# A change to a kernel

A Trainium2 kernel in raw Bass for eight cores. Each change is traced through the code before it is run; then its result is given, and at the end why.

## The inputs

From the reference program:

~~~python
kernel_name = 'mk_prb_d1_jaxref_2048_974eb0'
def setup_inputs(seed: int = 0):
    np.random.seed(seed)
    _w = jnp.asarray
    def _L0_attn_setup():
        import jax, jax.numpy as jnp
        import numpy as np
        NUM_HEADS = 16
        WINDOW = 128
        PERSIST = 16
        key = jax.random.key(seed)
        ks = jax.random.split(key, 6)
        B, S, D, L = (2, 2048, 2048, 512)
        sd = 1.0 / np.sqrt(D)
        sl = 1.0 / np.sqrt(L)
        return {'x': jax.random.normal(ks[0], (B, S, D), dtype=jnp.float32), 'Wq': jax.random.normal(ks[1], (D, D), dtype=jnp.float32) * sd, 'Wkv': jax.random.normal(ks[2], (D, L), dtype=jnp.float32) * sd, 'Wk': jax.random.normal(ks[3], (L, D), dtype=jnp.float32) * sl, 'Wv': jax.random.normal(ks[4], (L, D), dtype=jnp.float32) * sl, 'Wo': jax.random.normal(ks[5], (D, D), dtype=jnp.float32) * sd}
    _L0_attn_in = _L0_attn_setup()
    def _L0_ffn_setup():
        import jax, jax.numpy as jnp
        import numpy as np
        B, S, D, DFF = (4, 4096, 2048, 8192)
        CAPACITY_FACTOR = 0.5
        K = int(CAPACITY_FACTOR * S)
        key = jax.random.key(seed)
        ks = jax.random.split(key, 5)
        hidden_states = jax.random.normal(ks[0], (B, S, D), dtype=jnp.float32)
        router_weight = jax.random.normal(ks[1], (D,), dtype=jnp.float32) * 0.02
        router_bias = jnp.zeros((1,), dtype=jnp.float32)
        w1 = jax.random.normal(ks[2], (D, DFF), dtype=jnp.float32) * (1.0 / np.sqrt(D))
        b1 = jnp.zeros((DFF,), dtype=jnp.float32)
        w2 = jax.random.normal(ks[3], (DFF, D), dtype=jnp.float32) * (1.0 / np.sqrt(DFF))
        b2 = jnp.zeros((D,), dtype=jnp.float32)
        return {'hidden_states': hidden_states, 'router_weight': router_weight, 'router_bias': router_bias, 'w1': w1, 'b1': b1, 'w2': w2, 'b2': b2}
    _L0_ffn_in = _L0_ffn_setup()
    _d = {
        "L0_attn_x": _L0_attn_in["x"],
        "L0_attn_Wq": _L0_attn_in["Wq"],
        "L0_attn_Wkv": _L0_attn_in["Wkv"],
        "L0_attn_Wk": _L0_attn_in["Wk"],
        "L0_attn_Wv": _L0_attn_in["Wv"],
        "L0_attn_Wo": _L0_attn_in["Wo"],
        "L0_ffn_router_weight": _L0_ffn_in["router_weight"],
        "L0_ffn_router_bias": _L0_ffn_in["router_bias"],
        "L0_ffn_w1": _L0_ffn_in["w1"],
        "L0_ffn_b1": _L0_ffn_in["b1"],
        "L0_ffn_w2": _L0_ffn_in["w2"],
        "L0_ffn_b2": _L0_ffn_in["b2"],
    }
    _x0 = _d["L0_attn_x"]
    _d["L0_attn_x"] = jax.random.normal(jax.random.fold_in(jax.random.key(seed), 1), (16, 2048, 2048), dtype=_x0.dtype)
    del _x0
    return _d
~~~

## The kernel

This version passes the check below. Parts that the changes do not touch are left out, as marked.

~~~python
import numpy as np
import ml_dtypes
import concourse.bass as bass
import concourse.mybir as mybir
from concourse.bass_utils import run_bass_kernel_spmd
F32 = mybir.dt.float32
BF16 = mybir.dt.bfloat16
F16 = mybir.dt.float16
AF = mybir.ActivationFunctionType
ALU = mybir.AluOpType
AX = mybir.AxisListType
BF = ml_dtypes.bfloat16
NCORES = 8
BPC = 2
S = 2048
Dm = 2048
DFF = 8192
L = 512
H = 16
HD = 128
PER = 16
BLK = 512
NB = BPC * S // BLK
BPB = S // BLK
NS = BLK // 128
NIT = NS * H
N_IT = NB * NIT
FB = 1024
NFB = BPC * S // FB
FS = FB // 128
NT = BPC * S // 128
SCALE = float(1.0 / np.sqrt(HD))
BIG = 1.0e30
EPS = 1e-5
RT = 8
RS = 12
KS = 6
RB = 6
G_Q, G_KV, G_H = 0, 8, 10
N_GRP = 42
F1_ORDER = [5, 2, 3, 1, 4, 6, 7]
F1_AT = {m: i + 1 for i, m in enumerate(F1_ORDER)}
F1_BANK = {5: 0, 2: 1, 3: 2, 1: 3, 4: 4, 6: 2, 7: 0}
WS_ID = {5: 0, 2: 1, 6: 2, 7: 3, 1: 4}
W2_ID = {6: 0, 7: 1, 4: 2, 3: 3, 1: 4, 2: 5, 5: 6}
F2_ORDER = [4, 7, 3, 1, 6, 2, 5]
F2_USES = {4: 1, 7: 1, 3: 2, 1: 1, 6: 1, 2: 2, 5: 2}
NG = 4 * NFB
T_WK, T_WV, T_WO = 0, 4, 8
N_TILES = 24
def _build_masks():
    m = np.full((3, 128, 272), BIG, dtype=np.float32)
    r = np.arange(128)[:, None]
    j = np.arange(256)[None, :]
    m[0, :, :256][(j >= 128) & (j <= 128 + r)] = 0.0
    m[1, :, :256][(j <= 15) | ((j >= r + 1) & (j <= r + 128))] = 0.0
    m[2, :, :256][(j >= r + 1) & (j <= r + 128)] = 0.0
    m[2, :, 256:] = 0.0
    return m.astype(BF)
class First:
    def __init__(self):
        self.visits = []
        for pair, alone in (((0, 1), 9), ((2, 3), 3)):
            for tb in pair:
                self.visits += [(n, (tb,)) for n in range(alone)]
            self.visits += [(n, pair) for n in range(alone, N_GRP - 3)]
            for tb in pair:
                self.visits += [(n, (tb,)) for n in range(N_GRP - 3, N_GRP)]
        self.casts = [n not in [k for k, _ in self.visits[:v]]
                      for v, (n, _) in enumerate(self.visits)]
        self.pos = []
        self.begin, self.end = [], []
        for v, (n, tbs) in enumerate(self.visits):
            self.begin.append(len(self.pos))
            self.pos += [(v, n, tb) for tb in tbs]
            self.end.append(len(self.pos) - 1)
        self.first_of = {}
        self.final_of = {}
        for p, (v, n, tb) in enumerate(self.pos):
            self.first_of.setdefault(tb, p)
            self.final_of[tb] = p
        self.ln_at = {t: t - FS for t in range(FS, 2 * FS)}
        self.ln_at.update({t: 19 + 4 * (t - 2 * FS) for t in range(2 * FS, NT)})
        self.ln_tile = {p: t for t, p in self.ln_at.items()}
        self.ln_load = {}
        for t in range(FS + 6, NT):
            self.ln_load.setdefault(self.ln_at[t] - 3, []).append(t)
        self.w2_at = {72 + 3 * u: u for u in range(32)}
        self.owner = [("set", i) for i in range(3)]
        self.tr_slot, self.slot = {}, {}
        for t in range(FS):
            self.tr_slot[t] = len(self.owner)
            self.owner += [("gate", t), ("tr", t)]
        for p in range(len(self.pos)):
            self.slot[p] = len(self.owner)
            self.owner += [("f1", p, j) for j in range(5)]
            if p in self.ln_tile:
                t = self.ln_tile[p]
                self.tr_slot[t] = len(self.owner)
                self.owner += [("gate", t), ("tr", t)]
    def x_buffer(self, t):
        if t < FS:
            return t
        return (8, 9, 7, 4, 5, 6, 8, 9)[t - FS] if t < 2 * FS else 7
    def x_uses(self, t):
        return [i for i in range(t + 1) if self.x_buffer(i) == self.x_buffer(t)]
    def stored(self, v):
        return sum(self.casts[i] for i in range(v % 2, v + 1, 2))
    def q_stored(self, m):
        return max(p for p, (v, n, tb) in enumerate(self.pos) if tb == m // 2 and n < G_H)
class Second:
    def __init__(self):
        self.units = []
        self.index = {}
        self.ring = []
        self.ring_end = []
        self.ring_period = []
        self.first_tile = {}
        self.parts = {}
        self.nslots = {}
        self.evac = []
        self.n_evac = {"V": 0, "A": 0}
        for p in range(-1, NB + 1):
            self.period(p)
        self.slots = [(p, l) for p in range(-1, NB + 1) for l in range(self.nslots[p])]
        self.base = [(m, sl, pr) for m in range(NB - 1) for sl in range(4) for pr in range(2)]
        self.base += [(NB - 1, sl, pr) for pr in range(2) for sl in range(4)]
    def tiles(self, p, ids):
        n = len(self.ring)
        self.ring += ids
        self.ring_end += [None] * len(ids)
        self.ring_period += [p] * len(ids)
        return n
    def unit(self, key, engine, n):
        g = len(self.units)
        self.units.append(key)
        self.index[key] = g
        self.first_tile[g] = n
        self.n_evac[engine] += 1
        self.evac.append((engine, self.n_evac[engine]))
        return g
    def period(self, p):
        todo = []
        def out(m, subs):
            for sl in range(4):
                n = self.tiles(p, [T_WO + sl * 4 + r for r in range(4)])
                for s in subs:
                    g = self.unit(("wo", m, sl, s), "V", n)
                    todo.append((g, 0, 2))
                    todo.append((g, 1, 2))
                self.ring_end[n:n + 4] = [len(self.units)] * 4
        if 1 <= p < NB:
            out(p - 1, range(NS))
        if p + 1 < NB:
            for t in range(4):
                n = self.tiles(p, [T_WK + t])
                for j in range(4):
                    todo.append((self.unit(("k", p + 1, t * 4 + j), "A", n), 0, 1))
                self.ring_end[n] = len(self.units)
            for t in range(4):
                n = self.tiles(p, [T_WV + t])
                for s in range(NS):
                    todo.append((self.unit(("v", p + 1, t, s), "V", n), 0, 1))
                self.ring_end[n] = len(self.units)
        if p == NB - 1:
            out(p, (0, 1))
        if p == NB:
            out(p - 1, (2, 3))
        cost = {"wo": 8, "k": 4, "v": 4}
        if 0 <= p < NB:
            total = sum(cost[self.units[g][0]] for g, _, _ in todo)
            self.nslots[p] = NIT
            done = 0
            for part in todo:
                key = self.units[part[0]]
                c = cost[key[0]]
                first = 2 * H + 5 if key[:2] == ("wo", p) else 0
                begin = 2 * H if p == 0 else 0
                l = begin + int((done + c / 2) * (NIT - begin) / total)
                l = max(first, min(NIT - 1, l))
                self.parts.setdefault((p, l), []).append(part)
                done += c
        else:
            first = 0 if p < 0 else 4
            l = first - 1
            for part in todo:
                if part[1] == 0:
                    l += 1
                self.parts.setdefault((p, l), []).append(part)
            self.nslots[p] = l + 2
    def finished(self, slot):
        return [g for g, part, of in self.parts.get(slot, []) if part == of - 1]
def build():
    nc = bass.Bass("TRN2", target_bir_lowering=False)
    F = First()
    P = Second()
    U = P.index
    x_d = nc.dram_tensor("x", [BPC, S, Dm], F32, kind="ExternalInput").ap()
    wq_d = nc.dram_tensor("wq", [Dm, Dm], F32, kind="ExternalInput").ap()
    wkv_d = nc.dram_tensor("wkv", [Dm, L], F32, kind="ExternalInput").ap()
    wk_d = nc.dram_tensor("wk", [L, Dm], F32, kind="ExternalInput").ap()
    wv_d = nc.dram_tensor("wv", [L, Dm], F32, kind="ExternalInput").ap()
    wo_d = nc.dram_tensor("wo", [Dm, Dm], F32, kind="ExternalInput").ap()
    rw_d = nc.dram_tensor("rw", [Dm], F32, kind="ExternalInput").ap()
    rb_d = nc.dram_tensor("rb", [1], F32, kind="ExternalInput").ap()
    w1_d = nc.dram_tensor("w1", [Dm, DFF], F32, kind="ExternalInput").ap()
    b1_d = nc.dram_tensor("b1", [DFF], F32, kind="ExternalInput").ap()
    w2_d = nc.dram_tensor("w2", [DFF, Dm], F32, kind="ExternalInput").ap()
    b2_d = nc.dram_tensor("b2", [Dm], F32, kind="ExternalInput").ap()
    y_d = nc.dram_tensor("y", [BPC, S, Dm], F32, kind="ExternalOutput").ap()
    wt_d = nc.dram_tensor("wt", [N_TILES, 128, 4, 512], BF16).ap()
    w2s_d = nc.dram_tensor("w2s", [4, 7, 2, 2, 128, 4, 512], BF16).ap()
    xnT_d = nc.dram_tensor("xnT_d", [4, 128, 2, 4, 8, 128], F16).ap()
    h_d = nc.dram_tensor("h_d", [NFB, 32, 128, 2048], BF16).ap()
    q_d = nc.dram_tensor("q_d", [NFB, 128, H, 2, BLK], BF16).ap()
    kvl_d = nc.dram_tensor("kvl_d", [NFB, 128, 4, 2, BLK], BF16).ap()
    wr_d = nc.dram_tensor("wr_d", [N_GRP, 128, 2, 8, 256], BF16).ap()
    part_d = nc.dram_tensor("part_d", [NFB, 4, 128, FS, 512], F32).ap()
# ... lines 219 to 222 left out
    def att_source(t):
        if t < T_WV:
            w, r, c = wk_d, 0, t - T_WK
        elif t < T_WO:
            w, r, c = wv_d, 0, t - T_WV
        else:
            w, r, c = wo_d, (t - T_WO) % 4, (t - T_WO) // 4
        return w[r * 512:(r + 1) * 512,
                 c * 512:(c + 1) * 512].rearrange("(c p) n -> p c n", p=128)
    def group_source(n, half):
        if n < G_KV:
            w, c = wq_d, n
        elif n < G_H:
            w, c = wkv_d, n - G_KV
        else:
            w, c = w1_d, n - G_H
        return w[half * 1024:(half + 1) * 1024,
                 c * 256:(c + 1) * 256].rearrange("(c p) n -> p c n", p=128)
    _BASE = 16512
    def A(name, shape, dtype, offset):
        return nc.alloc_sbuf_tensor_at(name, shape, dtype, offset=_BASE + offset)
    id_bf = A("id_bf_sb", [128, 128], BF16, 0)
    id_h = A("id_h_sb", [128, 128], F16, 256)
# ... lines 246 to 251 left out
    b2row = A("b2row", [1, 4, 2, 256], BF16, 2752)
    s0c = A("s0c", [128, NT], F32, 6848)
    s1c = A("s1c", [128, NT], F32, 6976)
    rstd = A("rstd", [128, NT], F32, 7104)
    vareps = A("vareps", [128, NT], F32, 7232)
    mhalf = A("mhalf", [128, 1], F32, 7360)
    tgate = A("tgate", [128, NT], F32, 7392)
    gcol = A("gcol", [128, NT], F32, 7520)
    ngcol = A("ngcol", [128, NT], F32, 7648)
    bnst = [A("bnst%d" % j, [128, 24], F32, 7776 + 96 * j) for j in range(2)]
    mvar = [A("mvar%d" % j, [128, 2], F32, 7968 + 32 * j) for j in range(2)]
# ... lines 263 to 266 left out
    xT = [{m: A("xT%d_%d" % (m, j), [128, 4, 8, 128], F16, o_x[j] + 32768 + 8192 * i)
           for i, m in enumerate((6, 1, 4))} for j in range(2)]
    wraw = [A("wraw%d" % j, [128, 2, 8, 256], BF16, o_z + 114688 + 8192 * j) for j in range(2)]
    wsum = [A("wsum%d" % j, [128, 5, 8, 128], BF16, o_z + 131072 + 10240 * j)
# ... lines 271 to 289 left out
    id_f32 = A("id_f32_sb", [128, 128], F32, o_p + 768)
    ring = [A("ring%d" % j, [128, 4, 512], BF16, o_z + 4096 * j) for j in range(RT)]
    kvlatT = [A("kvlatT%d" % j, [128, 4, BLK], BF16, o_z + 32768 + 4096 * j) for j in range(2)]
    qT = [A("qT%d" % j, [128, H, BLK], BF16, o_z + 40960 + 16384 * j) for j in range(2)]
    kbuf = A("kbuf", [128, KS, H, 128], BF16, o_z + 81920)
    vper = [A("vper%d" % j, [128, Dm], BF16, o_z + 106496 + 4096 * j) for j in range(2)]
# ... lines 296 to 310 left out
    ps_f = [nc.alloc_psum_tensor("ps%d" % j, [128, 512], F32) for j in range(8)]
    ps_d, ps_s, ps_p, ps_o = ps_f[0:4], ps_f[4:6], ps_f[6], ps_f[7]
    def as_bf(ps):
        return ps[:].bitcast(BF16)
    def as_h(ps):
        return ps[:].bitcast(F16)
    def sem(name):
        return nc.alloc_semaphore(name)
# ... lines 319 to 328 left out
    l_w = [sem("l_w%d" % j) for j in range(2)]
    v_ws, t_f1, v_f1, a_f1 = sem("v_ws"), sem("t_f1"), sem("v_f1"), sem("a_f1")
    st_h = [sem("st_h%d" % j) for j in range(2)]
    l_w2, v_w2, a_w2 = sem("l_w2"), sem("v_w2"), sem("a_w2")
    st_w2, c_att = sem("st_w2"), sem("c_att")
    t_d, v_d, a_d = sem("t_d"), sem("v_d"), sem("a_d")
    l_ring = [sem("l_ring%d" % j) for j in range(RT)]
    l_q = [sem("l_q%d" % j) for j in range(2)]
    l_kvl = [sem("l_kvl%d" % j) for j in range(2)]
    l_base = [sem("l_base%d" % j) for j in range(RB)]
    st_part = [sem("st_part%d" % j) for j in range(RB)]
# ... lines 340 to 349 left out
    def x_rows(t):
        return x_d[t * 128 // S, t * 128 % S:t * 128 % S + 128, :]
    NPOS = len(F.pos)
    NV = len(F.visits)
    def f1_done(p, m):
        return 7 * p + F1_AT[m]
    A5, A2, A12, A21, A22, A11 = range(1, 7)
    V12, VY, V21, VU, V22, V11 = range(1, 7)
    def f1_event(p, i):
        return 6 * p + i
    def f1_bank(p, m):
        return ps_f[(F.slot[p] + F1_BANK[m]) % 8]
    def tr_bank(t, hf):
        return ps_f[(F.tr_slot[t] + hf) % 8]
    def wait_slot_free(e, slot):
        kind, *what = F.owner[slot]
# ... lines 366 to 377 left out
    def wait_bank_left(e, b):
        n = len(F.owner)
        wait_slot_free(e, max(i for i in range(n - 8, n) if i % 8 == b))
    def wait_results_stored(e, p):
        for j in range(2):
            e.wait_ge(st_h[j], 16 * len(range(j, p + 1, 2)))
    def wait_rows_loaded(e, t):
        e.wait_ge(l_x[F.x_buffer(t)], 16 * len(F.x_uses(t)))
    def wait_all_base_stored(e):
        for j in range(RB):
            e.wait_ge(st_part[j], 16 * len(range(j, len(P.base), RB)))
    evac_sem = {"V": v_d, "A": a_d}
    def wait_unit_evicted(e, g):
        engine, n = P.evac[g]
        e.wait_ge(evac_sem[engine], n)
    def wait_evicted(e, key):
        wait_unit_evicted(e, U[key])
    def wait_tile(e, n):
        e.wait_ge(l_ring[n % RT], 16 * (n // RT + 1))
    def f2_done(G, st, k):
        return 56 * G + 8 * st + k + 1
    def f2_added(G, st, k):
        uses = [F2_USES[m] for m in F2_ORDER]
        return 80 * G + 8 * sum(uses[:st]) + uses[st] * (k + 1)
    def f2_tile(G, st, D, ch):
        return 28 * G + 4 * st + 2 * D + ch
    S_AT = {7: 1, 1: 2, 6: 3, 2: 4, 5: 5}
    S_BUF = {7: 0, 1: 1, 6: 0, 2: 1, 5: 0}
    T_AT = {6: 1, 3: 2, 1: 3, 4: 4, 7: 5}
    WS_AT = {5: 1, 2: 1, 1: 2, 6: 3, 7: 3}
    B_ADD = [((1, 0), (1, 4), (1, 2)), ((0, 1), (1, 3), (1, 5)),
             ((0, 0), (2, 1), (2, 5)), ((1, 1), (2, 2), (3, 3))]
    def base_n(m, sl, s):
        return P.base.index((m, sl, s // 2))
    def slot_k(n):
        return n % KS
    def window(it):
        t = it // NIT % BPB * NS + it % NIT // H
        return t >= 1, t >= 2
    def columns(it):
        back, first = window(it)
        return slice(0 if back else 128, 272 if first else 256)
    def tensor_program(e):
        def setup():
            e.wait_ge(d_id, 48)
            e.wait_ge(d_small, 48)
            e.wait_ge(v_set, 1)
            e.transpose(as_bf(ps_f[0])[:, 0:16], stg_bf[:], id_bf[0:16, 0:16]).then_inc(t_set, 1)
            e.wait_ge(d_b1, 16)
            e.transpose(ps_f[1][:, 0:64], stg_f32[:], id_f32[0:64, 0:64]).then_inc(t_set, 1)
            e.matmul(ps_f[2][:, 0:1], ones_row[:], rb_sb[:], start=True,
                     stop=True).then_inc(t_set, 1)
        def transposes(t):
            e.wait_ge(a_xn, t + 1)
            src = xn0[t % 3] if t < FS else xn
            for hf in range(2):
                a = F.tr_slot[t] + hf
                if a >= 8:
                    wait_slot_free(e, a - 8)
                for c in range(8):
                    i = e.transpose(as_h(tr_bank(t, hf))[:, c * 128:(c + 1) * 128],
                                    src[:, 8 * hf + c, :], id_h[:])
                i.then_inc(t_tr, 1)
        def gate(t):
            e.wait_ge(v_tr, t + 1)
            e.wait_ge(a_tr, t + 1)
            if t == 0:
                e.wait_ge(a_set, 1)
            for c in range(16):
                src = (xr[t // FS][:, t % FS // 4, c // 8, t % 4, c % 8, :] if t < 2 * FS
                       else xnt[:, c // 8, c % 8, :])
                i = e.matmul(tr_bank(t, 0)[:, 0:1], src, rwT[:, c:c + 1],
                             start=(c == 0), stop=(c == 15))
            i.then_inc(t_gate, 1)
        def ffn1(p):
            v, n, tb = F.pos[p]
            x, T, raw, sums = xr[tb % 2], xT[tb % 2], wraw[v % 2], wsum[v % 2]
            moving = {5: x[:, 1, 1], 2: x[:, 0, 0], 3: x[:, 1, 0], 1: T[1][:],
                      4: T[4][:], 6: T[6][:], 7: x[:, 0, 1]}
            for m in F1_ORDER:
# ... lines 458 to 476 left out
                for c in range(8):
# ... lines 478 to 483 left out
                    i = e.matmul(f1_bank(p, m)[:], w, moving[m][:, :, c, :],
                                 start=(c == 0 and m not in (6, 7)), stop=(c == 7),
                                 skip_group_check=m in (6, 7))
                i.then_inc(t_f1, 1)
                t = F.ln_tile.get(p)
                if t is not None and m == 3:
# ... lines 490 to 530 left out
        def dense(g, part, parts):
# ... lines 532 to 539 left out
            if kind == "k":
# ... lines 541 to 543 left out
                if key[2] == 0:
                    e.wait_ge(l_kvl[m % 2], 16 * (m // 2 + 1))
                for c in range(4):
                    i = e.matmul(ps[:], ring[n % RT][:, c, j * 128:(j + 1) * 128],
                                 kvlatT[m % 2][:, c, :], start=(c == 0), stop=(c == 3))
            elif kind == "v":
                s = key[3]
                if s == 0:
                    wait_tile(e, n)
                for c in range(4):
                    i = e.matmul(ps[:], kvlatT[m % 2][:, c, s * 128:(s + 1) * 128],
                                 ring[n % RT][:, c, :], start=(c == 0), stop=(c == 3))
            else:
                sl, s = key[2], key[3]
                if sl == 0 and part == 0:
                    e.wait_ge(a_av, m * NIT + (s + 1) * H)
                for c in range(part * 8, part * 8 + 8):
                    if s % 2 == 0 and c % 4 == 0:
                        wait_tile(e, n + c // 4)
                    i = e.matmul(ps[:], qT[m % 2][:, c, s * 128:(s + 1) * 128],
                                 ring[(n + c // 4) % RT][:, c % 4, :],
                                 start=(c == 0), stop=(c == 15))
            if part == parts - 1:
                i.then_inc(t_d, 1)
        def scores(it):
            m, s, h = it // NIT, it % NIT // H, it % H
            b2 = it % 2
            if it % NIT == 0:
                e.wait_ge(l_q[m % 2], 16 * (m // 2 + 1))
                wait_evicted(e, ("k", m, 15))
            if it % (NIT * BPB) == 0:
# ... lines 575 to 579 left out
            back, first = window(it)
            q = qT[m % 2][:, h, s * 128:(s + 1) * 128]
            a, b = slot_k(m * NS + s + KS - 1), slot_k(m * NS + s)
            ps = ps_s[b2]
            if back and a < b:
# ... lines 585 to 607 left out
        def attend(it):
            m, s, h = it // NIT, it % NIT // H, it % H
            if it % NIT == 0:
                wait_evicted(e, ("v", m, 3, NS - 1))
            if it % (NIT * BPB) == 0:
                e.wait_ge(v_per, 2 * (m // BPB) + 2)
# ... lines 614 to 620 left out
            hs = slice(h * 128, (h + 1) * 128)
            keys = [vbuf[:, slot_k(m * NS + s + KS - 1), hs], vbuf[:, slot_k(m * NS + s), hs],
                    vper[m // BPB][:, hs]]
            seen = [0] * back + [1] + [2] * first
# ... lines 625 to 633 left out
        gate(FS - 1)
        for p in range(NPOS):
            ffn1(p)
        for p, l in P.slots:
# ... lines 638 to 649 left out
    def vector_program(e):
# ... lines 651 to 653 left out
        def norm_stats(t):
            wait_rows_loaded(e, t)
            src = xs[F.x_buffer(t)]
            for k in range(4):
                e.bn_stats(bnst[t % 2][:, k * 6:(k + 1) * 6],
                           src[:, k * 512:(k + 1) * 512]).then_inc(v_bn, 1)
            e.wait_ge(v_bn, 4 * (t + 1))
            e.bn_aggr(mvar[t % 2][:], bnst[t % 2][:]).then_inc(v_mv, 1)
            e.wait_ge(v_mv, t + 1)
            e.tensor_scalar(vareps[:, t:t + 1], mvar[t % 2][:, 1:2], EPS, None,
                            ALU.add).then_inc(v_var, 1)
        def norm_coef(t):
            e.wait_ge(g_rstd, t + 1)
            e.scalar_tensor_tensor(s1c[:, t:t + 1], mvar[t % 2][:, 0:1], -1.0,
                                   rstd[:, t:t + 1], ALU.mult, ALU.mult).then_inc(v_s, 1)
            e.tensor_scalar(s0c[:, t:t + 1], rstd[:, t:t + 1], 1.0, None,
                            ALU.add).then_inc(v_s, 1)
        def evict_tr(t):
            if t < 2 * FS:
                e.wait_ge(t_tr, 2 * t + 1)
                dst = xr[t // FS][:, t % FS // 4, 0, t % 4, :, :]
            else:
                e.wait_ge(t_tr, 2 * t + 2)
                dst = xnt[:, 0, :, :]
            e.tensor_copy(dst, as_h(tr_bank(t, 0)).rearrange("p (c n) -> p c n", n=128)
                          ).then_inc(v_tr, 1)
        def weight_sum(v, i):
            x, out = wraw[v % 2], wsum[v % 2]
            if i == 0:
                e.wait_ge(l_w[v % 2], 32 * (v // 2 + 1))
                if v >= 2:
                    e.wait_ge(t_f1, f1_done(F.end[v - 2], 7))
                e.tensor_tensor(out[:, 0:2].rearrange("q i c n -> q c i n"),
                                x[:, 0].rearrange("q c (i n) -> q c i n", i=2),
# ... lines 688 to 737 left out
        def combine(p, step):
            b = p % 2
            psm = {m: f1_bank(p, m) for m in F1_ORDER}
            if step == V12:
                e.wait_ge(t_f1, f1_done(p, 3))
                e.wait_ge(a_f1, f1_event(p, A2))
                i = e.tensor_tensor(psm[2][:], psm[3][:], m5c[:], ALU.add)
            elif step == VY:
                e.wait_ge(t_f1, f1_done(p, 1))
                if p >= 1:
                    e.wait_ge(v_f1, f1_event(p - 1, V22))
                i = e.tensor_tensor(m12[:], psm[1][:], m2c[b][:], ALU.subtract)
            elif step == V21:
                e.wait_ge(t_f1, f1_done(p, 4))
                i = e.tensor_tensor(psm[4][:], psm[4][:], m2c[b][:], ALU.add)
            elif step == VU:
                e.wait_ge(v_f1, f1_event(p, V21))
                i = e.tensor_tensor(m2c[b][:], psm[4][:], m12[:], ALU.add)
            elif step == V22:
                e.wait_ge(t_f1, f1_done(p, 6))
                i = e.tensor_tensor(psm[6][:], psm[6][:], m12[:], ALU.add)
            else:
                e.wait_ge(t_f1, f1_done(p, 7))
                e.wait_ge(v_f1, f1_event(p, VU))
                i = e.tensor_tensor(psm[7][:], m2c[b][:], psm[7][:], ALU.subtract)
# ... lines 763 to 780 left out
        weight_sum(0, 2)
        for p in range(NPOS):
            v, n, tb = F.pos[p]
            u = F.w2_at.get(p)
            after = F.ln_tile.get(p + 1)
# ... lines 786 to 807 left out
        def evict(g):
            key = P.units[g]
            kind, m = key[0], key[1]
            ps = ps_d[g % 4]
            e.wait_ge(t_d, g + 1)
            if kind == "v":
                t, s = key[2], key[3]
                if m > 0 and s == 0:
                    e.wait_ge(t_av, (m - 1) * NIT + 2 * H + 4 * t + 4)
                i = e.tensor_copy(vbuf[:, slot_k(m * NS + s), t * 512:(t + 1) * 512], ps[:])
            else:
                sl, s = key[2], key[3]
                n = base_n(m, sl, s)
                e.wait_ge(l_base[n % RB], 16 * (n // RB + 1))
                r = m * NS + s
                i = e.scalar_tensor_tensor(base[n % RB][:, s % 2, :], base[n % RB][:, s % 2, :],
                                           s0c[:, r:r + 1], ps[:], ALU.mult, ALU.add)
            i.then_inc(v_d, 1)
        def persist(b):
            sk = slot_k(b * BPB * NS)
            wait_evicted(e, ("k", b * BPB, 15))
            e.tensor_copy(kper[b][:], kbuf[:, sk, :, 0:PER]).then_inc(v_per, 1)
            wait_evicted(e, ("v", b * BPB, 3, NS - 1))
            e.wait_ge(g_zero, 2)
            e.tensor_copy(vper[b][0:PER, :], vbuf[0:PER, sk, :]).then_inc(v_per, 1)
        def mask_max(it):
            m, s = it // NIT, it % NIT // H
            t = (m % BPB) * NS + s
            cols = columns(it)
            ps = ps_s[it % 2]
            e.wait_ge(t_sc, it + 1)
            e.tensor_tensor_reduce(ps[:, cols], ps[:, cols], masks_sb[:, min(t, 2), cols],
                                   1.0, 3.0e38, ALU.add, ALU.min,
                                   negmax[it % 4][:]).then_inc(v_max, 1)
        def invert(it):
            e.wait_ge(a_exp, it + 1)
            e.reciprocal(rinv[it % 4][:], rsum[it % 4][:]).then_inc(v_inv, 1)
        def normalize(it):
            b4 = it % 4
            e.wait_ge(v_inv, it + 1)
            p = p_sb[b4][:, columns(it)]
            e.tensor_scalar(p, p, rinv[b4][:], None, ALU.mult).then_inc(v_p, 1)
        before = []
        for p, l in P.slots:
            it = p * NIT + l
            if it == 0:
                wait_results_stored(e, NPOS - 1)
                for j in range(4):
                    e.memset(p_sb[j][:, 256:384], 0.0).then_inc(v_set, 1)
# ... lines 857 to 860 left out
            before = P.finished((p, l))
            if p >= 0 and l == 0 and p % BPB == 0 and p < NB:
                persist(p // BPB)
            if p >= 0 and 0 <= it < N_IT:
# ... lines 865 to 869 left out
        def hidden_sum(G, m):
# ... lines 871 to 873 left out
            if m == 7:
# ... lines 875 to 877 left out
                else:
                    e.wait_ge(t_d, len(P.units))
                i = e.tensor_tensor(out, a12, a22, ALU.subtract)
            elif m == 1:
# ... lines 882 to 894 left out
        def add_product(G, st, k):
# ... lines 896 to 905 left out
            for i, j, sign in uses[m]:
# ... lines 907 to 917 left out
                else:
                    for b, (quad, behind, ahead) in enumerate(B_ADD):
                        if quad == (i, j) and ahead == (Q, m):
                            e.wait_ge(g_base, 32 * fb + 8 * b + k + 1)
# ... lines 922 to 931 left out
    def scalar_program(e):
        for t in range(1, FS, 2):
            e.dma_start(out=xs[t][:], in_=x_rows(t)).then_inc(l_x[t], 16)
        def setup():
            e.wait_ge(t_set, 1)
            e.copy(rwT[:], as_bf(ps_f[0])[:, 0:16]).then_inc(a_set, 1)
            e.wait_ge(t_set, 2)
            e.copy(b1T[:], ps_f[1][:, 0:64]).then_inc(a_set, 1)
            e.wait_ge(t_set, 3)
            e.activation(out=rbh[:], in_=ps_f[2][:, 0:1], func=AF.Copy,
                         scale=0.5).then_inc(a_set, 1)
# ... lines 943 to 955 left out
        def evict_tr(t):
            e.wait_ge(t_tr, 2 * t + 2)
            dst = (xr[t // FS][:, t % FS // 4, 1, t % 4, :, :] if t < 2 * FS
                   else xnt[:, 1, :, :])
            e.copy(dst, as_h(tr_bank(t, 1)).rearrange("p (c n) -> p c n", n=128)
                   ).then_inc(a_tr, 1)
        def evict_gate(t):
            e.wait_ge(t_gate, t + 1)
            e.copy(tgate[:, t:t + 1], tr_bank(t, 0)[:, 0:1]).then_inc(a_gate, 1)
        def copy_product(p, m):
            e.wait_ge(t_f1, f1_done(p, m))
            if m == 5 and p >= 1:
                e.wait_ge(v_f1, f1_event(p - 1, V12))
            elif m == 2 and p >= 2:
                e.wait_ge(v_f1, f1_event(p - 2, V11))
            dst = m5c if m == 5 else m2c[p % 2]
            e.copy(dst[:], f1_bank(p, m)[:]).then_inc(a_f1, 1)
        def result(p, i, k):
            v, n, tb = F.pos[p]
            ready, m = {(0, 1): (V12, 2), (1, 0): (VU, 4), (1, 1): (V22, 6),
                        (0, 0): (V11, 7)}[i, k]
# ... lines 977 to 980 left out
            if n < G_KV:
                ins = e.activation(out=out, in_=src, func=AF.Copy, scale=-SCALE)
            elif n < G_H:
                ins = e.copy(out, src)
            else:
                c = 2 * (n - G_H) + i
                ins = e.activation(out=out, in_=src, func=AF.Gelu_apprx_tanh,
                                   bias=b1T[:, c:c + 1])
            ins.then_inc(a_f1, 1)
        def copy_w2(u):
            e.wait_ge(l_w2, 32 * (u + 1))
            if u > 0:
                e.wait_ge(st_w2, 16 * u)
            for k in range(2):
                e.copy(w2sum[:, 5 + k].rearrange("q a h n -> q (a h) n"),
                       w2raw[:, k, :, :, k, :].rearrange("q a h n -> q (a h) n")
                       ).then_inc(a_w2, 1)
# ... lines 998 to 1007 left out
        apply_norm(FS)
        for p in range(NPOS):
            t, after = F.ln_tile.get(p), F.ln_tile.get(p + 1)
            copy_product(p, 5)
# ... lines 1012 to 1026 left out
        def evict(g):
            key = P.units[g]
            m, j = key[1], key[2]
            ps = ps_d[g % 4]
            e.wait_ge(t_d, g + 1)
            if m > 0:
                e.wait_ge(t_sc, (m - 1) * NIT + 2 * H + j + 1)
            sk = slot_k(m * NS)
            src = ps[:].rearrange("p (s n) -> p s n", n=128)
            if sk + NS <= KS:
                i = e.copy(kbuf[:, sk:sk + NS, j, :], src)
            else:
                e.copy(kbuf[:, sk:KS, j, :], src[:, 0:KS - sk, :])
                i = e.copy(kbuf[:, 0:sk + NS - KS, j, :], src[:, KS - sk:NS, :])
            i.then_inc(a_d, 1)
        def exponent(it):
            b4 = it % 4
            e.wait_ge(v_max, it + 1)
            if it >= 4:
                e.wait_ge(t_pT, it - 3)
            cols = columns(it)
            if it < 4:
                e.wait_ge(v_set, 7)
            e.activation(out=p_sb[b4][:, cols], in_=ps_s[it % 2][:, cols], func=AF.Exp,
                         bias=negmax[b4][:], scale=-1.0,
                         accum_out=rsum[b4][:]).then_inc(a_exp, 1)
        def copy_pT(it):
            e.wait_ge(t_pT, it + 1)
            if it >= 2:
                e.wait_ge(t_av, it - 1)
            back, first = window(it)
            cols = slice(0 if back else 128, 384 if first else 256)
            e.copy(pT_sb[it % 2][:, cols], as_bf(ps_p)[:, cols]).then_inc(a_pT, 1)
        def copy_out(it):
            m, s, h = it // NIT, it % NIT // H, it % H
            e.wait_ge(t_av, it + 1)
            e.copy(qT[m % 2][:, h, s * 128:(s + 1) * 128],
                   ps_o[:, 0:128]).then_inc(a_av, 1)
        before = []
        for p, l in P.slots:
            it = p * NIT + l
            for g in before:
                if P.evac[g][0] == "A":
                    evict(g)
            before = P.finished((p, l))
            if p >= 0 and 0 <= it < N_IT:
                exponent(it)
            if p >= 0 and 0 <= it - 2 < N_IT:
                copy_pT(it - 2)
            if p >= 0 and 0 <= it - 3 < N_IT:
                copy_out(it - 3)
        def load_hidden(G):
            if G == 1:
                e.wait_ge(t_av, N_IT)
                wait_all_base_stored(e)
            else:
                e.wait_ge(t_f2, f2_done(G - 2, 6, 7))
                e.wait_ge(v_S, 5 * (G - 1))
            e.dma_start(out=hT[G % 2][:].rearrange("p n i k t -> p n (i k t)"),
                        in_=h_d[G // 4, 8 * (G % 4):8 * (G % 4) + 8].rearrange("n p t -> p n t")
                        ).then_inc(l_hT[G % 2], 16)
        def store_rows(fb, i, sl):
            e.wait_ge(v_f2, f2_added(4 * fb + 3, 5 if i else 6, sl // 2 * 4 + 3))
            row = fb * FB + i * 512
            e.dma_start(out=y_d[row // S, row % S:row % S + 512, sl * 512:(sl + 1) * 512]
                        .rearrange("(s p) n -> p s n", p=128),
                        in_=acc[:, sl, 4 * i:4 * i + 4, :]).then_inc(st_y[4 * i + sl], 16)
        for G in range(NG):
            if G + 1 < NG:
                load_hidden(G + 1)
            if G % 4 == 3:
                for i in (1, 0):
                    for sl in range(4):
                        store_rows(G // 4, i, sl)
    def sync_program(e):
        def load_rows(t):
            b, uses = F.x_buffer(t), F.x_uses(t)
            if len(uses) > 1:
                e.wait_ge(a_xn, uses[-2] + 1)
            elif b == 9:
                e.wait_ge(t_set, 2)
            e.dma_start(out=xs[b][:], in_=x_rows(t)).then_inc(l_x[b], 16)
        def store_weights(v):
            e.wait_ge(l_w[v % 2], 32 * (v // 2 + 1))
            e.dma_start(out=wr_d[F.visits[v][0]], in_=wraw[v % 2][:]).then_inc(st_wr[v % 2], 16)
        def store_transposed(t):
            e.wait_ge(v_tr, t + 1)
            e.wait_ge(a_tr, t + 1)
            hf, s = (t - 2 * FS) // 4, t % 4
            e.dma_start(out=xnT_d[hf][:, :, s].rearrange("p h c n -> p h (c n)"),
                        in_=xnt[:].rearrange("p h c n -> p h (c n)")).then_inc(st_xnT, 16)
        def load_tokens(tb):
            e.wait_ge(t_f1, f1_done(F.final_of[tb - 2], 7))
            e.wait_ge(st_xnT, 16 * 2 * FS)
            for hf in range(2):
                e.dma_start(out=xr[tb % 2][:, hf], in_=xnT_d[2 * (tb - 2) + hf]
                            ).then_inc(l_xr[tb % 2], 16)
        def store_w2(u):
            Q, pair, D = u // 8, u % 8 // 2, u % 2
            e.wait_ge(v_w2, 3 * (u + 1))
            e.wait_ge(a_w2, 2 * (u + 1))
            a = pair % 2 * 2
            e.dma_start(out=w2s_d[Q, :, D, pair // 2, :, a:a + 2, :]
                        .rearrange("m p a n -> p m (a n)"),
                        in_=w2sum[:].rearrange("p m a h n -> p m (a h n)")).then_inc(st_w2, 16)
        def store_result(p):
            v, n, tb = F.pos[p]
            e.wait_ge(a_f1, f1_event(p, A11))
            if n >= G_H:
                dst = h_d[tb, n - G_H]
            elif n >= G_KV:
                j = 2 * (n - G_KV)
                dst = kvl_d[tb, :, j:j + 2].rearrange("p i k t -> p (i k t)")
            else:
                dst = q_d[tb, :, 2 * n:2 * n + 2].rearrange("p i k t -> p (i k t)")
            e.dma_start(out=dst, in_=hst[p % 2][:].rearrange("p i k t -> p (i k t)")
                        ).then_inc(st_h[p % 2], 16)
        e.dma_start(out=id_bf[:], in_=id_bf_d).then_inc(d_id, 16)
        e.dma_start(out=id_h[:], in_=id_h_d).then_inc(d_id, 16)
        for t in range(0, FS, 2):
            load_rows(t)
            if t == 0:
                e.dma_start(out=id_f32[:], in_=id_f32_d).then_inc(d_id, 16)
                e.dma_start(out=stg_f32[:], in_=b1_d.rearrange("(p c) -> p c", c=128)
                            ).then_inc(d_b1, 16)
        e.wait_ge(a_xn, 4)
        for t in range(FS, FS + 6):
            load_rows(t)
        for i in range(3):
            e.dma_start(out=masks_sb[:, i, :], in_=masks_d[i]).then_inc(d_mask, 16)
        for p in range(NPOS):
            if p in F.begin and F.casts[F.begin.index(p)]:
                store_weights(F.begin.index(p))
            for t in F.ln_load.get(p, ()):
                load_rows(t)
            t = F.ln_tile.get(p - 1)
            if t is not None and t >= 2 * FS:
                store_transposed(t)
            if p - 1 in F.w2_at:
                store_w2(F.w2_at[p - 1])
            for tb in (2, 3):
                if p == F.final_of[tb - 2] + 1:
                    load_tokens(tb)
            if p < NPOS - 1:
                store_result(p)
        def load_queries(m):
            if m >= 2:
                e.wait_ge(t_d, U["wo", m - 2, 3, NS - 1] + 1)
            e.dma_start(out=qT[m % 2][:], in_=q_d[m // 2, :, :, m % 2, :]).then_inc(l_q[m % 2], 16)
        def load_latent(m):
            if m >= 2:
                e.wait_ge(t_d, U["v", m - 2, 3, NS - 1] + 1)
            e.dma_start(out=kvlatT[m % 2][:], in_=kvl_d[m // 2, :, :, m % 2, :]).then_inc(l_kvl[m % 2], 16)
        def load_tile(n):
            if n >= RT:
                e.wait_ge(t_d, P.ring_end[n - RT])
            e.dma_start(out=ring[n % RT][:], in_=wt_d[P.ring[n]]).then_inc(l_ring[n % RT], 16)
        def load_operand(n):
            G, i = n // 28, n % 28
            if n >= RS:
                G0, i0 = (n - RS) // 28, (n - RS) % 28
                e.wait_ge(t_f2, f2_done(G0, i0 // 4, i0 // 2 % 2 * 4 + 3))
            st, D, ch = i // 4, i // 2 % 2, i % 2
            e.dma_start(out=ring2[n % RS][:],
                        in_=w2s_d[G % 4, W2_ID[F2_ORDER[st]], D, ch]
                        ).then_inc(l_ring2[n % RS], 16)
        e.wait_ge(t_f1, f1_done(F.final_of[2], 7))
        wait_results_stored(e, F.q_stored(NB - 1))
        e.wait_ge(c_att, 16 * N_TILES)
        load_latent(0)
        for n in range(RT):
            load_tile(n)
        load_queries(0)
        load_latent(1)
        store_result(NPOS - 1)
        e.wait_ge(t_f1, f1_done(NPOS - 1, 7))
        load_queries(1)
        for n in range(RT, len(P.ring)):
            p = P.ring_period[n]
            if p > P.ring_period[n - 1]:
                if p == 1:
                    wait_results_stored(e, NPOS - 1)
                    e.wait_ge(st_w2, 16 * 32)
                    e.dma_start(out=hT[0][:].rearrange("p n i k t -> p n (i k t)"),
                                in_=h_d[0, 0:8].rearrange("n p t -> p n t")
                                ).then_inc(l_hT[0], 16)
                if 2 <= p + 1 < NB:
                    load_latent(p + 1)
                if 2 <= p < NB:
                    load_queries(p)
            load_tile(n)
        e.wait_ge(t_av, N_IT)
        for n in range(28 * NG):
            load_operand(n)
        for j in range(8):
            e.wait_ge(st_y[j], 16 * NFB)
    def gpsimd_program(e):
        e.dma_start(out=stg_bf[:], in_=rw_d.rearrange("(p c) -> p c", c=128)
                    ).then_inc(d_small, 16)
        e.dma_start(out=rb_sb[:], in_=rb_d[None, :]).then_inc(d_small, 16)
        e.dma_start(out=b2row[:].rearrange("p l j n -> p (l j n)"), in_=b2_d[None, :]
                    ).then_inc(d_small, 16)
        def inverse_std(t):
            e.wait_ge(v_var, t + 1)
            e.tensor_tensor(rstd[:, t:t + 1], vareps[:, t:t + 1], mhalf[:],
                            ALU.pow).then_inc(g_rstd, 1)
        def load_group(v):
            n = F.visits[v][0]
            if v >= 2:
                e.wait_ge(v_ws, 3 * (v - 1))
                e.wait_ge(t_f1, f1_done(F.end[v - 2], 4))
                e.wait_ge(st_wr[v % 2], 16 * F.stored(v - 2))
            for half in range(2):
                src = group_source(n, half) if F.casts[v] else wr_d[n][:, half]
                e.dma_start(out=wraw[v % 2][:, half], in_=src).then_inc(l_w[v % 2], 16)
        def load_w2(u):
            if u == 0:
                e.wait_ge(a_xn, 2 * FS)
            else:
                e.wait_ge(v_w2, 3 * u)
                e.wait_ge(a_w2, 2 * u)
            for a in range(2):
                r, c = (u // 2 * 2 + a) * 256, u % 2 * 1024
                e.dma_start(out=w2raw[:, :, a].rearrange("p i h j n -> p i (h j n)"),
                            in_=w2_d[r:r + 256, c:c + 1024].rearrange("(i p) n -> p i n", p=128)
                            ).then_inc(l_w2, 16)
        e.wait_ge(v_set, 2)
        for t in range(FS + 1):
            inverse_std(t)
            if t in (2, 6):
                load_group(t // 4)
        n_cast = 0
        for p in range(NPOS):
            if p + 1 in F.ln_tile and F.ln_tile[p + 1] > FS:
                inverse_std(F.ln_tile[p + 1])
            for v in range(2, NV):
                if F.end[v - 2] == p:
                    load_group(v)
            if p + 3 in F.w2_at:
                load_w2(F.w2_at[p + 3])
            if p >= 83 and p % 3 == 2 and n_cast < N_TILES:
                e.dma_start(out=wt_d[n_cast], in_=att_source(n_cast)).then_inc(c_att, 16)
                n_cast += 1
        e.wait_ge(t_f1, f1_done(NPOS - 1, 7))
        for b in range(BPC):
            e.memset(vper[b][:], 0.0).then_inc(g_zero, 1)
        e.wait_ge(v_f1, f1_event(NPOS - 1, V11))
        e.wait_ge(a_f1, f1_event(NPOS - 1, A11))
        wait_results_stored(e, NPOS - 1)
        def load_base(n):
            m, sl, pr = P.base[n]
            if n >= RB:
                e.wait_ge(st_part[n % RB], 16 * (n // RB))
            r = (m % BPB) * BLK + pr * 256
            e.dma_start(out=base[n % RB][:],
                        in_=x_d[m // BPB, r:r + 256, sl * 512:(sl + 1) * 512]
                        .rearrange("(s p) n -> p s n", p=128)).then_inc(l_base[n % RB], 16)
        def store_part(n):
            m, sl, pr = P.base[n]
            s = m % 2 * NS + pr * 2
            wait_evicted(e, ("wo", m, sl, pr * 2 + 1))
            e.dma_start(out=part_d[m // 2, sl][:, s:s + 2, :],
                        in_=base[n % RB][:]).then_inc(st_part[n % RB], 16)
# ... lines 1290 to 1295 left out
        def load_base2(n):
            fb, b, k = n // 32, n // 8 % 4, n % 8
            (i, j), _, _ = B_ADD[b]
            if n >= 3:
                e.wait_ge(g_base, n - 2)
            else:
                e.wait_ge(a_pT, N_IT)
                e.wait_ge(t_av, N_IT)
            D, u = k // 4, i * 4 + k % 4
            e.dma_start(out=base2[n % 3][:],
                        in_=part_d[fb, 2 * D:2 * D + 2, :, u, j * 256:(j + 1) * 256]
                        .rearrange("l p n -> p l n")).then_inc(l_base2[n % 3], 16)
        def add_base2(n):
            fb, b, k = n // 32, n // 8 % 4, n % 8
            (i, j), (Q, m), _ = B_ADD[b]
            D, u = k // 4, i * 4 + k % 4
            e.wait_ge(l_base2[n % 3], 16 * (n // 3 + 1))
            e.wait_ge(v_f2, f2_added(4 * fb + Q, F2_ORDER.index(m), k))
            out = acc[:, 2 * D:2 * D + 2, u, j * 256:(j + 1) * 256]
            e.tensor_tensor(out, out, base2[n % 3][:], ALU.add).then_inc(g_base, 1)
# ... lines 1316 to 1324 left out
        def _(e):
            tensor_program(e)
        @block.vector
        def _(e):
            vector_program(e)
        @block.scalar
        def _(e):
            scalar_program(e)
        @block.sync
        def _(e):
            sync_program(e)
        @block.gpsimd
        def _(e):
            gpsimd_program(e)
    mybir.codegen_inst_isa_subclasses(nc)
    return nc
_NC_CACHE = {}
def kernel(L0_attn_x, L0_attn_Wq, L0_attn_Wkv, L0_attn_Wk, L0_attn_Wv, L0_attn_Wo,
# ... lines 1343 to 1345 left out
    weights = {
# ... lines 1347 to 1349 left out
        "wv": np.ascontiguousarray(np.asarray(L0_attn_Wv, dtype=np.float32)),
        "wo": np.ascontiguousarray(np.asarray(L0_attn_Wo, dtype=np.float32)),
        "rw": np.ascontiguousarray(np.asarray(L0_ffn_router_weight, dtype=np.float32)),
        "rb": np.ascontiguousarray(np.asarray(L0_ffn_router_bias, dtype=np.float32)),
# ... lines 1354 to 1362 left out
    for c in range(NCORES):
        d = {"x": x[c * BPC:(c + 1) * BPC]}
        d.update(weights)
        in_maps.append(d)
    res = run_bass_kernel_spmd(nc, in_maps, core_ids=list(range(NCORES)))
    return np.concatenate([r["y"] for r in res.results], axis=0)
if __name__ == "__main__":
    rng = np.random.default_rng(0)
# ... lines 1371 to 1387 left out
~~~

## The check

Each version is built for the chip and then run in the instruction-level simulator with its race detector on. The run must end, and the outputs must be finite and agree with the reference within bounds. A version can fail by a data race, a semaphore race, a deadlock, NaN or inf, wrong values, a read of memory that it has not written, or a refusal by the build. The simulator fills memory that was never written with NaN and refuses most reads of bytes that still belong to an earlier tile.

## Change 1, to the kernel above

~~~diff
--- before.py
+++ after.py
@@ -61,11 +61,9 @@
     def __init__(self):
         self.visits = []
         for pair, alone in (((0, 1), 9), ((2, 3), 3)):
-            for tb in pair:
-                self.visits += [(n, (tb,)) for n in range(alone)]
-            self.visits += [(n, pair) for n in range(alone, N_GRP - 3)]
-            for tb in pair:
-                self.visits += [(n, (tb,)) for n in range(N_GRP - 3, N_GRP)]
+            self.visits += [(n, (pair[0],)) for n in range(alone)]
+            self.visits += [(n, pair) for n in range(alone, N_GRP)]
+            self.visits += [(n, (pair[1],)) for n in range(alone)]
         self.casts = [n not in [k for k, _ in self.visits[:v]]
                       for v, (n, _) in enumerate(self.visits)]
         self.pos = []
@@ -80,7 +78,7 @@
             self.first_of.setdefault(tb, p)
             self.final_of[tb] = p
         self.ln_at = {t: t - FS for t in range(FS, 2 * FS)}
-        self.ln_at.update({t: 19 + 4 * (t - 2 * FS) for t in range(2 * FS, NT)})
+        self.ln_at.update({t: 11 + 4 * (t - 2 * FS) for t in range(2 * FS, NT)})
         self.ln_tile = {p: t for t, p in self.ln_at.items()}
         self.ln_load = {}
         for t in range(FS + 6, NT):
@@ -106,8 +104,6 @@
         return [i for i in range(t + 1) if self.x_buffer(i) == self.x_buffer(t)]
     def stored(self, v):
         return sum(self.casts[i] for i in range(v % 2, v + 1, 2))
-    def q_stored(self, m):
-        return max(p for p, (v, n, tb) in enumerate(self.pos) if tb == m // 2 and n < G_H)
 class Second:
     def __init__(self):
         self.units = []
@@ -1141,6 +1137,30 @@
                 dst = q_d[tb, :, 2 * n:2 * n + 2].rearrange("p i k t -> p (i k t)")
             e.dma_start(out=dst, in_=hst[p % 2][:].rearrange("p i k t -> p (i k t)")
                         ).then_inc(st_h[p % 2], 16)
+        def load_queries(m):
+            if m >= 2:
+                e.wait_ge(t_d, U["wo", m - 2, 3, NS - 1] + 1)
+            e.dma_start(out=qT[m % 2][:], in_=q_d[m // 2, :, :, m % 2, :]).then_inc(l_q[m % 2], 16)
+        def load_latent(m):
+            if m >= 2:
+                e.wait_ge(t_d, U["v", m - 2, 3, NS - 1] + 1)
+            e.dma_start(out=kvlatT[m % 2][:],
+                        in_=kvl_d[m // 2, :, :, m % 2, :]).then_inc(l_kvl[m % 2], 16)
+        def load_tile(n):
+            if n >= RT:
+                e.wait_ge(t_d, P.ring_end[n - RT])
+            e.dma_start(out=ring[n % RT][:], in_=wt_d[P.ring[n]]).then_inc(l_ring[n % RT], 16)
+        def begin_attention():
+            e.wait_ge(t_f1, f1_done(F.final_of[2], 7))
+            wait_results_stored(e, F.final_of[0] + 1)
+            e.wait_ge(c_att, 16 * N_TILES)
+            load_latent(0)
+            load_tile(0)
+            load_tile(1)
+            load_queries(0)
+            for n in range(2, RT):
+                load_tile(n)
+            load_latent(1)
         e.dma_start(out=id_bf[:], in_=id_bf_d).then_inc(d_id, 16)
         e.dma_start(out=id_h[:], in_=id_h_d).then_inc(d_id, 16)
         for t in range(0, FS, 2):
@@ -1167,20 +1187,13 @@
             for tb in (2, 3):
                 if p == F.final_of[tb - 2] + 1:
                     load_tokens(tb)
+            if p == F.final_of[2] + 1:
+                begin_attention()
             if p < NPOS - 1:
                 store_result(p)
-        def load_queries(m):
-            if m >= 2:
-                e.wait_ge(t_d, U["wo", m - 2, 3, NS - 1] + 1)
-            e.dma_start(out=qT[m % 2][:], in_=q_d[m // 2, :, :, m % 2, :]).then_inc(l_q[m % 2], 16)
-        def load_latent(m):
-            if m >= 2:
-                e.wait_ge(t_d, U["v", m - 2, 3, NS - 1] + 1)
-            e.dma_start(out=kvlatT[m % 2][:], in_=kvl_d[m // 2, :, :, m % 2, :]).then_inc(l_kvl[m % 2], 16)
-        def load_tile(n):
-            if n >= RT:
-                e.wait_ge(t_d, P.ring_end[n - RT])
-            e.dma_start(out=ring[n % RT][:], in_=wt_d[P.ring[n]]).then_inc(l_ring[n % RT], 16)
+        store_result(NPOS - 1)
+        e.wait_ge(t_f1, f1_done(NPOS - 1, 7))
+        load_queries(1)
         def load_operand(n):
             G, i = n // 28, n % 28
             if n >= RS:
@@ -1190,17 +1203,6 @@
             e.dma_start(out=ring2[n % RS][:],
                         in_=w2s_d[G % 4, W2_ID[F2_ORDER[st]], D, ch]
                         ).then_inc(l_ring2[n % RS], 16)
-        e.wait_ge(t_f1, f1_done(F.final_of[2], 7))
-        wait_results_stored(e, F.q_stored(NB - 1))
-        e.wait_ge(c_att, 16 * N_TILES)
-        load_latent(0)
-        for n in range(RT):
-            load_tile(n)
-        load_queries(0)
-        load_latent(1)
-        store_result(NPOS - 1)
-        e.wait_ge(t_f1, f1_done(NPOS - 1, 7))
-        load_queries(1)
         for n in range(RT, len(P.ring)):
             p = P.ring_period[n]
             if p > P.ring_period[n - 1]:
~~~

### Trace

1. The diff, in order.
 - `First.__init__` visits: each pair now runs first block alone, then pair groups up to 41, then second block alone. This alters `pos`, `begin`, `end`, `casts`, `first_of`, `final_of`.
 - `ln_at` for tiles 16..31 starts at 11, not 19. It touches `xs[7]`, `xn`, `xnt`, the PSUM slots and `ln_load`.
 - `q_stored` is removed.
 - `load_queries`, `load_latent` and `load_tile` move up, and `begin_attention` is added. It touches `qT[0]`, `kvlatT`, `ring`, and waits on `t_f1`, `st_h`, `c_att`.
 - `begin_attention` is called at `p == F.final_of[2] + 1`, inside the loop.
 - The old block after the loop is removed, except `store_result(NPOS - 1)`, the `t_f1` wait and `load_queries(1)`.

2. Positions. The first pair has 9 + 2·33 + 9 = 84. tb0 groups 0..8 are p 0..8, group 9 is p 9 and 10, group 41 is p 73 and 74, and tb1 groups 0..8 are p 75..83. The second pair has 3 + 2·39 + 3 = 84: p 84..86, then 87..164, then 165..167. So NPOS stays 168, `first_of` = 0, 10, 84, 88 and `final_of` = 73, 83, 163, 167. Before, `final_of` was 80, 83, 164, 167. Every (n, tb) still occurs once.

3. Is `wr_d` read before its store has landed? The casting visits are 0..41, and visit 42 reloads group 0. `load_group(v)` waits `st_wr[v % 2] >= 16 * F.stored(v - 2)`, and the preceding call waited for `v - 3` on the other parity. All stores of visits up to v-2 are therefore seen. Visit 42 needs visit 0; visit 51 needs visit 0; the last groups, visit 92 for n = 41, need visit 41. `stored(40)` counts even visits 0..40, 21 of them, and the store of 40 is issued at sync p 71. Gpsimd asks for it at p = end[40] = 72. The order holds with no cycle.

4. Norm tiles. Tile 16 sits at p 11, tile 17 at 15, tile 31 at 71. `ln_load` puts `load_rows(16)` at p 8. `x_uses(16)` is [7, 10, 16], so it waits `a_xn >= 11`, and tile 10 belongs to p 2. `load_rows(17)` is at p 12 and waits `a_xn >= 17`, the same distance from `ln_at` as before (old p 20 with tile 16 at 19).
 Could `xnt`, written about p 11 rather than 19, overlap row buffers still in use? Transposing tile 16 waits `a_xn >= 17`, after all sixteen earlier normalisations; `evict_tr(16)` waits for that transpose. Their rows are consumed by then. The wait that protects `xnt` from the preceding store is in a left-out line; the spacing of 4 between tiles is unchanged.

5. PSUM slots. `owner` is built from `ln_tile`, so the pair of slots moves with the tile, and `wait_slot_free(e, a - 8)` keys on the same list. Tiles now fall on the first position of a pair visit (9, 11, 13...) rather than the second. Tiles 8..15 at p 0..7 already sit on positions that are both first and last of a visit. The bodies of `wait_slot_free` and part of `ffn1` are left out.

6. `load_tokens(2)` now comes at sync p 74. It waits `f1_done(73, 7)` = 518 and `st_xnT >= 256`. The 16 transposed stores run at p = 12, 16, ..., 72, all earlier on the same queue, so the queue does not wait for its own later work. Had the tiles kept 19 + 4k, tile 31 would store at p 80, after 74; the new constant removes that cycle. No tb0 position comes after 73, so overwriting `xr[0]` is ordered behind its last TensorE read. `load_tokens(3)` is at 84 with `f1_done(83, 7)`, before `first_of[3]` = 88. `token_sum` and its placement are left out; the gap is 10 positions for tb2 and 4 for tb3.

7. w2 work starts at p 72. `load_w2(0)` at gpsimd p 69 waits `a_xn >= 16`; `store_w2(0)` is at sync p 73, ahead of `load_tokens(2)`. The last norm tile is p 71, so overlap between the two streams shrinks.

8. Does `begin_attention` overwrite live token data? `ring` fills o_z + 0..32767, `kvlatT` 32768..40959, `qT[0]` 40960..57343. The earlier layout has `xr` followed by `xT` at `o_x[j] + 32768`, 24576 bytes, and `wraw` at o_z + 114688 = 2·57344. The `o_x` line is left out; these sums match block j at 57344·j. The loads therefore cover the even block only. `f1_done(163, 7)` = 1148 is the last tb2 product; positions 164..167 are all tb3 and read the odd block. The Trainium skill's TensorE page says matmuls complete in program order, so this count covers every earlier read.

9. The loads now run before w2 unit 31 (p 165), which earlier was stored before them. Could `w2raw` or `w2sum` lie there? These buffers were in use from p 72 while `xr[0]` and `xT[0]` held tb0 and tb2 tokens, so they cannot share those bytes.

10. DRAM reads. `load_latent(0)`, `load_latent(1)`, `load_queries(0)` and `load_queries(1)` read tb index m // 2 = 0. Those q rows are stored at p 0..7, and kv at p 8 and 9. `wait_results_stored(e, 74)` asks `st_h[0] >= 16·38` and `st_h[1] >= 16·37`. tb1's q at p 75..82 is not covered: who reads it? `load_latent(2)` runs at ring period 1, after `wait_results_stored(e, NPOS - 1)`, and `load_queries(2)` later. That closes the smaller wait.
 Can later stores fill the `st_h` count in place of early ones? The skill's DMA page warns of this for two transfers in flight on one semaphore. The stores alternate two `hst` buffers; the reuse wait lies in left-out lines of `result`, while p 0..9 are about 150 positions old.

11. Deadlock at sync p 164. `t_f1` needs tensor position 163; stores up to 163 and `store_w2(30)` at p 163 are already issued. `c_att` needs 24 casts, gpsimd p 83, 86, ..., 152. The loads with m < 2 or n < RT carry no waits. `store_result(164)` follows, then `store_w2(31)` at p 166. No waited event needs a store behind this block. `load_queries(1)`, in the odd block, still waits `f1_done(167, 7)`.

12. Removed block: `q_stored` has no other printed caller. Each buffer still gets one first load, so `l_ring`, `l_q` and `l_kvl` counts are unchanged, and `range(RT, len(P.ring))` still follows.

13. Forecast. No fault follows from the printed lines. The riskiest new access is the ring and `qT[0]` load while tb3 is still multiplying; `e.wait_ge(t_f1, f1_done(F.final_of[2], 7))` closes it. Left uncertain are the hidden `token_sum` placement and the hidden reuse waits. A pass is expected.

Verdict before the run: it passes the check (chance of passing: 88 in 100).

### Result

The version passed the check. It also gave the right result on a Trainium2 chip.

## Why change 1 passed

A near version deadlocked:

~~~text
DeadlockException: Deadlock detected!
simulate(): machine quiescent with 5 timeline(s) still parked — deadlock:
  Core 0: SP waits for an instruction of its own.
  Core 0: SP is stuck at I-50465 (EventSemaphore, just before kernel.py:1118): st_xnT (Sem131) is 224 and must be >= 256. SP I-50476 (DMACopy, kernel.py:1112) would add 16, but comes 11 instructions after this wait, on the same engine; 1 more instruction would add to it.
[cut]
~~~

From that version to this one:

~~~diff
--- before.py
+++ after.py
@@ -79,5 +79,5 @@
             self.final_of[tb] = p
         self.ln_at = {t: t - FS for t in range(FS, 2 * FS)}
-        self.ln_at.update({t: 19 + 4 * (t - 2 * FS) for t in range(2 * FS, NT)})
+        self.ln_at.update({t: 11 + 4 * (t - 2 * FS) for t in range(2 * FS, NT)})
         self.ln_tile = {p: t for t, p in self.ln_at.items()}
         self.ln_load = {}
~~~

The easiest place to break is the refill of `xr[0]`. The new visit order ends token block 0 at `final_of[0]` = 73 instead of 80, so the SP queue calls `load_tokens(2)` at p = 74. That function waits `e.wait_ge(st_xnT, 16 * 2 * FS)`, which is 256, or 16 stores. All of them are issued by `store_transposed` on the same queue, one position after each tile's `ln_at`.

With `11 + 4 * (t - 2 * FS)` the tiles 16..31 sit at p 11..71 and their stores at p 12..72, all ahead of the wait.

The near version keeps `19 + 4 * (t - 2 * FS)`. By p 74 only tiles 16..29 have been stored, the last at p 72: 14 stores, or 224. Tiles 30 and 31 would be stored at p 76 and 80, behind the wait. The message shows the same thing: `st_xnT` is 224 and must be at least 256, the next DMACopy comes later on the same engine, and one more would add to the count.

In the kernel before change 1 the old constant was safe because `final_of[0]` was 80: the last store came at p 80 and the wait at p 81.

The deciding rule comes from the code and the message: an engine that waits for its own later instruction never reaches it.

The trace in hindsight. The forecast was right. Step 6 decided it. It found the refill at p 74, the sixteen stores at p 12..72, and the late store at p 80 under the old constant; the near version's deadlock confirms that cycle. Step 2's positions, step 3's 21 stores, step 8's 1148 and block sizes, step 10's 38 and 37, and step 11's casts up to p 152 all recount correctly.

Step 5 is loose: before the change only tiles 16..30 sat on the second position of a pair visit, while tile 31, at p 79, sat on a visit of block 0 alone.

Steps 4, 5, 6 and 10 left doubts on left-out lines: the `xnt` reuse wait, `wait_slot_free`, the placement of `token_sum`, and the `hst` reuse wait. Step 8 inferred the layout from the printed offsets, and step 9 inferred it from when the buffers are in use. The simulator's pass settles these doubts for the checker, and the separate chip run gave the right result.

To carry over. When a reordering makes a block finish earlier and so moves a wait forward on a queue, count how many of the increments it needs are issued by that same queue, and check that the last of them still comes before the wait.
